# A change to a kernel

A Trainium2 kernel in raw Bass. Each change is traced through the code before it is run; then its result is given, and at the end why.

## The inputs

The reference program's inputs, by name, type and shape:

~~~text
x: float32 [4, 512, 128]
ctx_1024: float32 [4, 154, 128]
L0_attn_W_in: float32 [576, 128]
L0_attn_dw_weight: float32 [256, 4]
L0_attn_dw_bias: float32 [256]
L0_attn_W_bc: float32 [4096, 256]
L0_attn_W_out: float32 [128, 256]
L0_attn_skip: float32 [256]
L0_attn_A_log: float32 [32, 32]
L0_attn_dt_bias: float32 [32]
L0_xattn_Wq: float32 [128, 128]
L0_xattn_bq: float32 [128]
L0_xattn_Wk: float32 [128, 128]
L0_xattn_bk: float32 [128]
L0_xattn_Wv: float32 [128, 128]
L0_xattn_bv: float32 [128]
L0_ffn_gate_w: float32 [15, 128]
L0_ffn_fc1_w: float32 [15, 256, 128]
L0_ffn_fc1_b: float32 [15, 256]
L0_ffn_geglu_mult: float32 [15, 128]
L0_ffn_fc2_w: float32 [15, 128, 128]
L0_ffn_fc2_b: float32 [15, 128]
L0_ffn_s_fc1_w: float32 [512, 128]
L0_ffn_s_fc1_b: float32 [512]
L0_ffn_s_geglu_mult: float32 [256]
L0_ffn_s_fc2_w: float32 [128, 256]
L0_ffn_s_fc2_b: float32 [128]
~~~

## The kernel

This version passes the check below. Parts that the changes do not touch are left out, as marked.

~~~python
import concourse.bass as bass
from concourse import mybir
from contextlib import ExitStack
B, T, D = 4, 512, 128
DI, H, NS, DH, KW = 256, 32, 32, 8, 4
L = 32
NC = T // L
HG = 4
G = H // HG
UG = 4
U = G // UG
UT = UG * T
TT = T // 128
CT = 128 // L
S = 154
# ... lines 16 to 22 left out
BZ, BX, CZ, CX = range(4)
ORDER = [E, E + 1] + list(range(E))
AHEAD = ((UG,), (UG + 1,), (UG + 2, UG + 3), ())
HEAD = [("val", 0), ("val", 1), ("dt",), ("kd",), ("ut", 0), ("ut", 1)]
# ... lines 27 to 29 left out
REC_STEPS = 3 + 4 * (L - 1)
# ... lines 31 to 34 left out
MAIN_STEPS = 10
# ... lines 36 to 48 left out
def ring_orders():
    act = [("dtb", g) for g in range(UG)]
    dve = [("c", g) for g in range(UG)]
    for u in range(U):
        act += [("bc", u * UG + s, c) for s in range(u, UG) for c in range(4)]
        dve += [("dtn", 2 * u)] + [("rn", u * UG, c) for c in (BX, CZ, CX, BZ)]
        act += [("ub", u, c) for c in range(CT)]
        for s in range(UG):
# ... lines 57 to 60 left out
            if s + 1 < UG:
                dve += [("rn", g + 1, c) for c in (BX, CZ, CX, BZ)]
# ... lines 63 to 71 left out
def build(nc, xT, x, ctxT, WinT, Wbc, WoutT, skip, A_log, dtb, cw, cb, Wq, bq, Wk, bk, Wv, bv,
# ... lines 73 to 78 left out
    AX = mybir.AxisListType.X
    ctx = ExitStack()
    with ctx:
# ... lines 82 to 96 left out
        causal_sb = sb("causal_sb", 128, L)
        chunk_sb = sb("chunk_sb", 128, T)
        own_sb = sb("own_sb", 128, HG + 1)
# ... lines 100 to 113 left out
        NT = sb("NT", 128, 4, G * T)
        coef = sb("coef", 128, 2, G * T)
        dt_rep = sb("dt_rep", 128, G * T)
        winv = sb("winv", 128, G * T)
# ... lines 118 to 120 left out
        u_tok = sb("u_tok", 128, TT, DI)
        prod = sb("prod", 128, 2, 2, T)
        nag = sb("nag", 128, 2, T)
        dt_parts = sb("dt_parts", 128, T, dtype=bf16)
        c_parts = sb("c_parts", 128, T, dtype=bf16)
        rn = sb("rn", 128, T)
        rn_parts = sb("rn_parts", 128, 2, T, dtype=bf16)
        dX = sb("dX", 128, NC, 2, UG, DH)
        ctx_sb = sb("ctx_sb", 128, S)
        phi = sb("phi", 128, 4, G * NC)
        xres = sb("xres", 128, TT, D)
        stats = sb("stats", 128, TT, 6)
        mv = sb("mv", 128, TT, 2)
        rstd = sb("rstd", 128, TT)
# ... lines 135 to 143 stand in the diff
        v_pad = NT[:, 3, 0:2 * (T + 3)].rearrange("p (h t) -> p h t", h=2)
        log_p = NT[:, 3, 3 * T:4 * T]
        rest = NT[:, 3, UT:UT + T]
        x_next = NT[:, 1, T:2 * T]
        sq = nag
        gm = winv
        def u_bd(u):
            return dt_rep[:, u * UT:(u + 1) * UT].rearrange("p (c t m) -> p c t m", c=CT, t=TT)
        def um(g):
            return coef[:, 0, g * T:(g + 1) * T].rearrange("p (t c m) -> p t c m", t=TT, c=CT)
        def kT(u):
            return coef[:, 1, u * UT:(u + 1) * UT].rearrange("p (s c t k) -> p s c t k", s=2, c=2, t=TT)
        wide = raw_sb[:, :, :, :].rearrange("p s c t -> p (s c t)")
        su = wide[:, 0:1024].rearrange("p (t i) -> p t i", t=TT)
        sg = wide[:, 1024:2048].rearrange("p (t i) -> p t i", t=TT)
        yf = wide[:, 2048:3072].rearrange("p (t i) -> p t i", t=TT)
        yfT = wide[:, 3072:4096].rearrange("p (j k t) -> p j k t", j=2, k=2)
        def raw(g):
            u, s = divmod(g, UG)
            if s < 2:
                return raw_sb[:, s]
            if u == 0:
                return NT[:, s, UT:2 * UT].rearrange("p (c t) -> p c t", c=4)
            return coef[:, s - 2, 0:UT].rearrange("p (c t) -> p c t", c=4)
        NTf = NT[:, :, :].rearrange("p a t -> p (a t)")
# ... lines 169 to 174 left out
        coeff = coef[:, :, :].rearrange("p a t -> p (a t)")
# ... lines 176 to 216 left out
        v_free = sig("v_free")
        pads = sig("pads")
        pad_zeros = sig("pad_zeros")
# ... lines 220 to 225 left out
        sq_done = sig("sq_done")
        rec_steps = sig("rec_steps")
        sums_done = sig("sums_done")
        inv_done = sig("inv_done")
        norm_acc = sig("norm_acc")
        norm_root = sig("norm_root")
        rn_steps = sig("rn_steps")
        pool_main = sig("pool_main")
        main_steps = sig("main_steps")
        phi_done = sig("phi_done")
        um_done = sig("um_done")
        dx_psum = sig("dx_psum")
# ... lines 238 to 242 left out
        y_done = sig("y_done")
# ... lines 244 to 283 left out
        v_at = {k: i for i, k in enumerate(dve_ring)}
        def a_bank(key):
            return P[a_at[key] % 2]
        def v_bank(key):
            return P[2 + v_at[key] % 2]
        def grp(g):
            return slice(g * T, (g + 1) * T)
        def layer_norm(dve, steps, root, src, dst):
            if made(steps):
                dve.wait_ge(steps, made(steps))
            for t in range(TT):
                dve.bn_stats(stats[:, t, :], src[:, t, :]).then_inc(steps, one(steps))
            dve.wait_ge(steps, made(steps))
            for t in range(TT):
                dve.bn_aggr(mv[:, t, :], stats[:, t, :]).then_inc(steps, one(steps))
            dve.wait_ge(root, 1)
            dve.reciprocal(rstd[:, :], rstd[:, :]).then_inc(steps, one(steps))
            dve.wait_ge(steps, made(steps))
            for t in range(TT):
                dve.tensor_scalar(dst[:, t, :], src[:, t, :], mv[:, t, 0:1], rstd[:, t:t + 1],
                                           ALU.subtract, ALU.mult).then_inc(steps, one(steps))
        def split(dve, steps, parts, value, residue):
            dve.wait_ge(steps, made(steps))
            dve.tensor_copy(parts, value).then_inc(steps, one(steps))
            dve.wait_ge(steps, made(steps))
            dve.tensor_tensor(residue, value, parts, ALU.subtract).then_inc(steps, one(steps))
            dve.wait_ge(steps, made(steps))
            dve.tensor_copy(parts[64:128], residue[64:128]).then_inc(steps, one(steps))
            dve.wait_ge(steps, made(steps))
            dve.tensor_tensor(parts[96:128], residue[96:128], parts[96:128],
                              ALU.subtract).then_inc(steps, one(steps))
# ... lines 315 to 333 left out
        def head_drain(act, at, i):
# ... lines 335 to 340 left out
            else:
                act.activation(v_pad[:, i, 3:3 + T], P[k % 2][:, :], ACT.Copy).then_inc(a_free, 1)
# ... lines 343 to 346 left out
        def head_u(act, at, j):
            k = at[("ut", j)]
            act.wait_ge(a_full, k + 1)
            act.activation(u_tok[:, 2 * j:2 * j + 2, :].rearrange("p t i -> p (t i)"), P[k % 2][:, :],
                           ACT.Copy).then_inc(a_free, 1)
        def head_conv(dve, at, k):
            if k == 0:
                dve.wait_ge(a_free, at[("val", 1)] + 1)
                dve.wait_ge(pad_zeros, 1)
            for h in range(2):
                if made(conv_steps) > 1:
                    dve.wait_ge(conv_steps, made(conv_steps) - 1)
                if k == 0:
                    ins = dve.tensor_scalar(conv[:, h, :], v_pad[:, h, 0:T], cw_sb[:, h, 0:1],
                                            cb_sb[:, h:h + 1], ALU.mult, ALU.add)
                else:
                    ins = dve.scalar_tensor_tensor(
                        out=conv[:, h, :], in0=v_pad[:, h, k:k + T], scalar=cw_sb[:, h, k:k + 1],
                        in1=conv[:, h, :], op0=ALU.mult, op1=ALU.add)
                ins.then_inc(conv_steps, one(conv_steps))
        def head_dt_start(dve, at):
# ... lines 368 to 370 left out
            dve.tensor_scalar(log_p, exp_dt, -1.0 / LOG_TERMS * (-1) ** LOG_TERMS, None,
                                          ALU.mult).then_inc(dt_steps, one(dt_steps))
        def head_log(dve, k):
            dve.wait_ge(dt_steps, made(dt_steps))
            dve.scalar_tensor_tensor(
                out=log_p, in0=log_p, scalar=(1.0 if k % 2 else -1.0) / k, in1=exp_dt,
                op0=ALU.add, op1=ALU.mult).then_inc(dt_steps, one(dt_steps))
# ... lines 378 to 382 left out
        def head_c_parts(dve, at):
            dve.wait_ge(a_free, at[("kd",)] + 1)
            dve.scalar_tensor_tensor(out=log_p, in0=sig_k, scalar=K_MAX, in1=exp_dt,
                                     op0=ALU.mult, op1=ALU.mult).then_inc(dt_steps, one(dt_steps))
# ... lines 387 to 390 left out
        CONSTS = [(onehot_sb, onehot), (tiled_sb, tiled_eye), (causal_sb, causal),
                  (chunk_sb, chunk_on), (own_sb, own_head), (gw_sb, gwT), (bv_sb, bv)]
        a_in = prodf[:, 0:G]
# ... lines 394 to 397 left out
        first = {key: i for i, key in enumerate(HEAD)}
        with nc.Block() as block:
# ... lines 400 to 420 left out
            def _(pool):
                pool.memset(v_pad[:, :, 0:3], 0.0).then_inc(pad_zeros, 1)
                pool.memset(ones_sb[:, :], 1.0).then_inc(prep_pool, 1)
            @block.tensor
            def _(pe):
                for i in range(4):
                    head_product(pe, first, i, loads=6)
                for j in range(2):
                    head_transposes(pe, first, j)
            @block.vector
            def _(dve):
                for k in range(KW):
                    head_conv(dve, first, k)
                head_dt_start(dve, first)
# ... lines 435 to 437 left out
                head_c_parts(dve, first)
# ... lines 439 to 444 left out
                dve.tensor_scalar(neg_a[:, :], neg_a[:, :], -1.0, None, ALU.mult).then_inc(prep_dve, 1)
            @block.scalar
            def _(act):
                for i in range(4):
                    head_drain(act, first, i)
                head_silu(act)
                for j in range(2):
                    head_u(act, first, j)
# ... lines 453 to 456 left out
        with nc.Fori(0, B) as b:
            with nc.Block() as block:
                @block.sync
                def _(sp):
# ... lines 461 to 470 left out
                    sp.wait_ge(y_done, NC)
# ... lines 472 to 474 left out
                def _(pe):
# ... lines 476 to 480 left out
                    def ring_v(key, weights, moving):
                        k = v_at[key]
                        if k >= 2:
                            pe.wait_ge(v_free, k - 1)
# ... lines 485 to 497 left out
                    def norm_sum(u, n):
                        s, c = divmod(n, 4)
                        off = 124 - (c * 8 + s % 2 * HG)
                        pe.wait_ge(sq_done, 4 * UG * u + n + 1)
                        if u and n == 0:
                            pe.wait_ge(dx_done, 2 * HG * UG * u)
                        pe.matmul(P[4 + n // 8][:, :], onehot_sb[:, off:off + 128], sq[:, n % 2, :],
                                  start=(n % 8 == 0), stop=(n % 8 == 7)).then_inc(norm_acc, 1)
                    def u_blocks(u):
                        for c in range(CT):
                            k = a_at[("ub", u, c)]
                            pe.wait_ge(a_free, k - 1)
                            pe.matmul(P[k % 2][:, :].rearrange("p (t m) -> p t m", t=TT),
                                      tiled_sb[32 * c:32 * c + 32, :],
                                      u_tok[32 * c:32 * c + 32, :, u * 128:u * 128 + 128],
                                      start=True, stop=True).then_inc(a_full, 1)
                    def rn_cast(g):
                        pe.wait_ge(rn_steps, RN_STEPS * (g // 2 + 1))
                        for c in (BX, CZ, CX, BZ):
                            pick = (g % 2 * 4 + c) * 128
                            ring_v(("rn", g, c), rn_pick_sb[:, pick:pick + 128],
                                   rn_parts[:, g // 2 % 2, :])
                    def dt_rows_of(p):
                        ring_v(("dtn", p), dt_rows_sb[:, p * 128:p * 128 + 128], dt_parts[:, :])
                    def kt(g):
                        pe.wait_ge(main_steps, MAIN_STEPS * (g + 1))
                        for j in range(2):
                            o = a_bank(("kt", g, j))
                            pe.wait_ge(a_free, a_at[("kt", g, j)] - 1)
                            for t in range(TT):
                                last = pe.transpose(
                                    o[:, t * 128:t * 128 + 128],
                                    NT[:, 2 + j, g * T + t * 128:g * T + t * 128 + 128], eye_sb[:, :])
                            last.then_inc(a_full, 1)
                    def attend(g):
                        o = v_bank(("g", g))
                        pe.wait_ge(v_free, v_at[("g", g)] - 1)
                        for ch in range(NC):
                            s = slice(g * T + ch * L, g * T + ch * L + L)
                            for j in range(2):
                                for h in range(HG):
                                    r = slice(32 * h, 32 * h + 32)
                                    last = pe.matmul(o[r, ch * L:ch * L + L], NT[r, 2 + j, s], NT[r, j, s],
                                                     start=(j == 0), stop=(j == 1))
                        last.then_inc(v_full, 1)
                    def chunk_inputs(g):
                        pe.wait_ge(a_free, a_at[("kt", g, 1)] + 1)
                        pe.wait_ge(um_done, g + 1)
                        if g % UG == 0:
                            pe.wait_ge(norm_root, 2 * (g // UG + 1))
                        else:
                            pe.wait_ge(dx_done, 2 * HG * g)
                        for j in range(2):
                            for t in range(TT):
                                last = pe.matmul(P[4 + j][:, t * 128:t * 128 + 128],
                                                 kT(g // UG)[:, g % 2, j, t, :],
                                                 um(g)[:, t, :, :].rearrange("p c m -> p (c m)"),
                                                 start=True, stop=True)
                            last.then_inc(dx_psum, 1)
                    def outputs(u, ch):
                        t, c = divmod(ch, CT)
                        o = P[6 + t // 2]
                        if ch == 0:
                            pe.wait_ge(v_free, v_at[("g", u * UG + UG - 1)] + 1)
                        elif u == 0:
                            pe.wait_ge(xbd_done, HG * ch)
                        else:
                            pe.wait_ge(xbd_last, ch)
                        for m in range(UG):
                            g = u * UG + m
                            col = (t % 2) * DI + g * 32
                            oo = o[32 * c:32 * c + 32, col:col + 32]
                            s = slice(g * T + ch * L, g * T + ch * L + L)
                            last = pe.matmul(oo, gm[:, s], u_bd(u)[:, c, t, m * 32:m * 32 + 32],
                                             start=True, stop=(ch == 0))
                            if ch:
# ... lines 574 to 580 stand in the diff
                        k = a_at[("gate", j)]
                        pe.wait_ge(x_loaded, 32)
                        pe.wait_ge(a_free, k - 1)
                        for t in (2 * j, 2 * j + 1):
                            last = pe.matmul(P[k % 2][:, (t % 2) * DI:(t % 2 + 1) * DI],
                                             x_in[:, t * 128:t * 128 + 128], win_sb[:, 0:DI],
                                             start=True, stop=True)
                        last.then_inc(a_full, 1)
                    for u in range(U):
                        for n in range(4 * UG):
                            if u == 0:
                                bc(n // 4, n % 4)
                            elif n < 4 * (UG - 1):
                                bc(UG + 1 + n // 4, n % 4)
                            if n >= 1:
                                norm_sum(u, n - 1)
                            if u:
# ... lines 598 to 604 stand in the diff
                            g = u * UG + s
                            kt(g)
                            if s == 1:
                                chunk_inputs(g)
                                if u == 0:
                                    bc(UG, 2)
                            if s + 1 < UG:
                                rn_cast(g + 1)
                            if s != 1:
                                chunk_inputs(g)
                            if s == 2 and u == 0:
                                bc(UG, 3)
                            for k in AHEAD[s] if u == 0 else ():
# ... lines 618 to 630 left out
                    def keys():
                        pe.wait_ge(dx_done, 2 * HG * G)
# ... lines 633 to 650 left out
                    def mix(j):
                        pe.wait_ge(yft_done, j + 1)
                        pe.wait_ge(v_free, len(dve_ring))
# ... lines 654 to 671 left out
                    for ch in range(8, 12):
                        outputs(U - 1, ch)
# ... lines 674 to 685 left out
                def _(act):
# ... lines 687 to 689 left out
                    def drain_dt(g):
                        act.wait_ge(a_full, a_at[("dtb", g)] + 1)
                        act.activation(coef[:, 0, grp(g)], a_bank(("dtb", g))[:, :], ACT.Copy,
                                       scale=neg_a[:, g:g + 1]).then_inc(na_done, 1)
                        act.activation(dt_rep[:, grp(g)], a_bank(("dtb", g))[:, :],
# ... lines 695 to 702 left out
                    def drain_bc(g, c):
                        act.wait_ge(a_full, a_at[("bc", g, c)] + 1)
                        if g == UG:
                            act.wait_ge(main_steps, MAIN_STEPS)
                        if g < UG:
                            squares(g, c, a_bank(("bc", g, c))[:, :])
                        act.activation(raw(g)[:, c, :], a_bank(("bc", g, c))[:, :],
                                       ACT.Copy).then_inc(a_free, 1)
                    def drain_gate(j):
                        act.wait_ge(a_full, a_at[("gate", j)] + 1)
                        act.wait_ge(main_steps, MAIN_STEPS * (UG + 1))
                        act.activation(sg[:, 2 * j:2 * j + 2, :].rearrange("p t i -> p (t i)"),
                                       a_bank(("gate", j))[:, :], ACT.Silu).then_inc(a_free, 1)
                    def drain_dx(g):
                        for j in range(2):
                            act.wait_ge(dx_psum, 2 * g + j + 1)
                            if g == UG:
                                act.wait_ge(state_steps, STATE_STEPS * (NC - 1))
                            for h in range(HG):
                                r = slice(32 * h, 32 * h + 32)
                                act.activation(
                                    dX[r, :, j, g % UG, :],
                                    P[4 + j][r, :].rearrange("p (n h d) -> p n h d", h=HG, d=DH)[:, :, h, :],
                                    ACT.Copy).then_inc(dx_done, 1)
                    def spread(ch):
                        act.wait_ge(state_steps, STATE_STEPS * ch)
                        if ch >= 2:
# ... lines 730 to 737 stand in the diff
                            act.wait_ge(sums_done, g + 1)
                            act.activation(winv[:, grp(g)], winv[:, grp(g)], ACT.Exp,
                                           scale=-1.0).then_inc(inv_done, 1)
                    def own_blocks(u):
                        for c in range(CT):
                            act.wait_ge(a_full, a_at[("ub", u, c)] + 1)
                            for h in range(HG):
                                act.activation(
                                    u_bd(u)[:, c].rearrange("p t (m h d) -> p (t m) h d", h=HG, d=DH)[:, :, h, :],
                                    a_bank(("ub", u, c))[:, :].rearrange(
                                        "p (m h d) -> p m h d", h=HG, d=DH)[:, :, h, :],
                                    ACT.Copy, scale=own_sb[:, h:h + 1]).then_inc(a_free if h == HG - 1 else ub_part, 1)
                    def norm_roots(p):
# ... lines 751 to 753 left out
                        act.activation(rn[:, :], P[4 + p % 2][:, :], ACT.Sqrt).then_inc(norm_root, 1)
                    def logs(u):
                        for g in range(u * UG, (u + 1) * UG):
                            act.wait_ge(w_steps, 2 * (g + 1))
                            act.activation(winv[:, grp(g)], winv[:, grp(g)], ACT.Ln).then_inc(lnw_done, 1)
                    for u in range(U):
                        if u:
                            act.wait_ge(main_steps, MAIN_STEPS * UG)
                            act.wait_ge(dx_psum, 2 * UG)
                        for n in range(4 * UG):
                            if u == 0:
                                drain_bc(n // 4, n % 4)
                            else:
# ... lines 767 to 769 left out
                                squares(UG + n // 4, n % 4, raw(UG + n // 4)[:, n % 4, :])
# ... lines 771 to 776 left out
                            if u and n + 1 < NC:
                                spread(n + 1)
                        norm_roots(2 * u + 1)
                        act.wait_ge(rec_steps, REC_STEPS * (u + 1))
                        own_blocks(u)
                        for g in range(u * UG, (u + 1) * UG):
                            if g % UG >= 2:
                                act.wait_ge(dx_psum, 2 * (g - 1))
# ... lines 785 to 790 left out
                            for k in AHEAD[g] if u == 0 else ():
                                drain_dt(k)
                                drain(("c", k), coef[:, 1, grp(k)], a_bank(("c", k))[:, :], ACT.Copy)
# ... lines 794 to 822 left out
                @block.gpsimd
                def _(pool):
                    pool.memset(NT[:, ZZ, 0:UT:L], 1.0).then_inc(pads, 1)
                    pool.memset(NT[:, ZZ, UT::L], 1.0).then_inc(pads, 1)
                    def find_w(g):
                        pool.wait_ge(a_free, a_at[("dtb", g)] + 1)
                        pool.wait_ge(na_done, g + 1)
                        pool.tensor_tensor(winv[:, grp(g)], dt_rep[:, grp(g)], coef[:, 0, grp(g)],
                                           ALU.mult).then_inc(w_steps, 1)
                        if g < UG:
                            pool.wait_ge(v_free, v_at[("c", g)] + 1)
                        else:
                            pool.wait_ge(a_free, a_at[("c", g)] + 1)
# ... lines 836 to 841 stand in the diff
                            "p (a j) (g c) -> p a j g c", a=2, g=UG)
# ... lines 843 to 861 stand in the diff
                            if ch >= 2 and u == 0:
# ... lines 863 to 900 stand in the diff
                            find_w((u + 2) * UG - 1)
                        states(u)
                @block.vector
                def _(dve):
                    def drain_c(g):
                        dve.wait_ge(v_full, v_at[("c", g)] + 1)
                        dve.tensor_copy(coef[:, 1, grp(g)], v_bank(("c", g))[:, :]).then_inc(v_free, one(v_free))
                    for g in range(UG):
                        drain_c(g)
                    def products(u):
                        lo, hi, M = u * UT, (u + 1) * UT, UG * NC
                        if u == 0:
                            dve.wait_ge(a_free, a_at[("dtb", UG - 1)] + 1)
                            dve.wait_ge(na_done, UG)
                            dve.wait_ge(v_free, made(v_free))
                            dve.wait_ge(pads, 2)
                        else:
                            dve.wait_ge(a_free, a_at[("c", G - 1)] + 1)
                            dve.wait_ge(na_done, G)
                            dve.wait_ge(main_steps, made(main_steps))
                        dve.tensor_copy(NT[:, ZS, lo:hi:L], coef[:, 0, lo:hi:L]).then_inc(rec_steps, one(rec_steps))
                        dve.tensor_copy(NT[:, SZ, lo:hi:L], dt_rep[:, lo:hi:L]).then_inc(rec_steps, one(rec_steps))
                        dve.tensor_copy(NT[:, SS, lo:hi:L], coef[:, 1, lo:hi:L]).then_inc(rec_steps, one(rec_steps))
                        for t in range(1, L):
                            dve.wait_ge(rec_steps, made(rec_steps) - (1 if t > 1 else 0))
                            dve.tensor_tensor(
                                step_b[:, t % 2], NT[:, 0:2, lo + t - 1:hi:L],
                                dt_rep[:, lo + t:hi:L].unsqueeze(1).to_broadcast([128, 2, M]),
                                ALU.mult).then_inc(rec_steps, one(rec_steps))
                            dve.wait_ge(rec_steps, made(rec_steps) - 1)
                            dve.tensor_tensor(
                                step_a,
                                NT[:, 2:4, lo + t - 1:hi:L].unsqueeze(1).to_broadcast([128, 2, 2, M]),
                                coef[:, :, lo + t:hi:L].unsqueeze(2).to_broadcast([128, 2, 2, M]),
                                ALU.mult).then_inc(rec_steps, one(rec_steps))
                            dve.wait_ge(rec_steps, made(rec_steps))
                            dve.tensor_tensor(NT[:, 0:2, lo + t:hi:L], NT[:, 0:2, lo + t - 1:hi:L],
                                              step_a[:, 0], ALU.add).then_inc(rec_steps, one(rec_steps))
                            dve.tensor_tensor(NT[:, 2:4, lo + t:hi:L], step_b[:, t % 2], step_a[:, 1],
                                              ALU.add).then_inc(rec_steps, one(rec_steps))
# ... lines 941 to 944 left out
                            if t in SCAN_AT:
                                g = u * UG + SCAN_AT.index(t)
                                dve.wait_ge(lnw_done, g + 1)
                                dve.tensor_tensor_scan(winv[:, grp(g)], chunk_sb[:, :], winv[:, grp(g)],
                                                       0.0, ALU.mult, ALU.add).then_inc(sums_done, 1)
                        assert made(rec_steps) == REC_STEPS * (u + 1)
                    def inverse_norms(p):
                        dve.wait_ge(norm_root, p + 1)
                        dve.tensor_scalar(rn[:, :], rn[:, :], EPS_NORM, None, ALU.add).then_inc(rn_steps, one(rn_steps))
                        dve.wait_ge(rn_steps, made(rn_steps))
                        dve.reciprocal(rn[:, :], rn[:, :]).then_inc(rn_steps, one(rn_steps))
                        dve.wait_ge(rn_steps, made(rn_steps))
                        dve.wait_ge(v_full, v_at[("dtn", p)] + 1)
                        dve.scalar_tensor_tensor(
                            out=rn[:, :], in0=v_bank(("dtn", p))[:, :], scalar=own_sb[:, HG:HG + 1],
                            in1=rn[:, :], op0=ALU.add, op1=ALU.mult).then_inc(v_free, one(v_free))
                        dve.wait_ge(v_free, made(v_free))
                        split(dve, rn_steps, rn_parts[:, p % 2, :], rn[:, :], rn[:, :])
                        assert made(rn_steps) == RN_STEPS * (p + 1)
                    def normalise(g):
                        for c in (BX, CZ, CX, BZ):
                            dve.wait_ge(a_free, a_at[("bc", g, c)] + 1)
                            dve.wait_ge(v_full, v_at[("rn", g, c)] + 1)
                            dve.tensor_tensor(raw(g)[:, c, :], raw(g)[:, c, :],
                                              v_bank(("rn", g, c))[:, :], ALU.mult).then_inc(v_free, one(v_free))
                    def plane(p, g):
                        return NT[:, p, grp(g)]
                    def before(a):
                        return a.rearrange("p (c t) -> p c t", t=L)[:, :, 0:L - 1]
                    def after(a):
                        return a.rearrange("p (c t) -> p c t", t=L)[:, :, 1:L]
                    def q_kappa(g):
                        r = raw(g)
                        dve.wait_ge(pool_main, 3 * g + 1)
                        dve.wait_ge(v_free, made(v_free))
                        dve.tensor_tensor(r[:, BZ, :], r[:, BZ, :], nag[:, g % 2, :],
                                                        ALU.subtract).then_inc(main_steps, one(main_steps))
                        dve.tensor_tensor(after(prod[:, 0, 1, :]), before(plane(ZZ, g)),
                                                        after(r[:, BX, :]), ALU.mult).then_inc(main_steps, one(main_steps))
                        if made(main_steps) > 1:
                            dve.wait_ge(main_steps, made(main_steps) - 1)
                        dve.tensor_tensor(after(prod[:, 1, 0, :]), before(plane(ZS, g)),
                                                        after(r[:, BX, :]), ALU.mult).then_inc(main_steps, one(main_steps))
                        if made(main_steps) > 1:
                            dve.wait_ge(main_steps, made(main_steps) - 1)
                        dve.tensor_tensor(after(prod[:, 0, 0, :]), before(plane(SS, g)),
                                                        after(r[:, BZ, :]), ALU.mult).then_inc(main_steps, one(main_steps))
                        if made(main_steps) > 1:
                            dve.wait_ge(main_steps, made(main_steps) - 1)
                        dve.tensor_tensor(after(prod[:, 1, 1, :]), before(plane(SZ, g)),
                                                        after(r[:, BZ, :]), ALU.mult).then_inc(main_steps, one(main_steps))
                        dve.wait_ge(pool_main, 3 * g + 3)
                        dve.wait_ge(phi_done, g + 1)
                        if made(main_steps) > 1:
                            dve.wait_ge(main_steps, made(main_steps) - 1)
                        dve.tensor_tensor(
                            NT[:, 0:2, grp(g)], NT[:, 0:2, grp(g)],
                            r[:, CZ, :].unsqueeze(1).to_broadcast([128, 2, T]), ALU.mult).then_inc(main_steps, one(main_steps))
                        if made(main_steps) > 1:
                            dve.wait_ge(main_steps, made(main_steps) - 1)
                        dve.tensor_tensor(
                            NT[:, 2:4, grp(g)], NT[:, 2:4, grp(g)],
                            r[:, CX, :].unsqueeze(1).to_broadcast([128, 2, T]), ALU.mult).then_inc(main_steps, one(main_steps))
                        dve.wait_ge(main_steps, made(main_steps))
                        dve.tensor_tensor(NT[:, 0:2, grp(g)], NT[:, 0:2, grp(g)],
                                                        NT[:, 2:4, grp(g)], ALU.add).then_inc(main_steps, one(main_steps))
                        dve.wait_ge(main_steps, made(main_steps))
                        kv = NT[:, 2:4, grp(g)].rearrange("p j (c t) -> p j c t", t=L)
                        pv = prod[:, :, :, :].rearrange("p s j (c t) -> p s j c t", t=L)
                        dve.tensor_tensor(kv[:, :, :, 1:L], pv[:, 0, :, :, 1:L],
                                                        pv[:, 1, :, :, 1:L], ALU.subtract).then_inc(main_steps, one(main_steps))
                        dve.tensor_copy(kv[:, :, :, 0],
                                                      r[:, 0:2, :].rearrange("p j (c t) -> p j c t", t=L)[:, :, :, 0]).then_inc(main_steps, one(main_steps))
                        assert made(main_steps) == MAIN_STEPS * (g + 1)
                    def mask(g):
                        dve.wait_ge(v_full, v_at[("g", g)] + 1)
                        dve.tensor_tensor(
                            gm[:, grp(g)].rearrange("p (c t) -> p c t", t=L),
                            v_bank(("g", g))[:, :].rearrange("p (c t) -> p c t", t=L),
                            causal_sb[:, :].unsqueeze(1).to_broadcast([128, NC, L]), ALU.mult).then_inc(v_free, one(v_free))
                    for u in range(U):
                        products(u)
# ... lines 1027 to 1034 stand in the diff
                            q_kappa(g0 + s)
                            if s > 0:
                                mask(g0 + s - 1)
                            if s == 1:
                                inverse_norms(2 * u + 1)
                            if s + 1 < UG:
                                normalise(g0 + s + 1)
                        if u:
                            mask(g0 + UG - 1)
                    dve.wait_ge(main_steps, made(main_steps))
                    dve.tensor_tensor(su, u_tok[:, :, :],
                                      skip_sb[:, :].unsqueeze(1).to_broadcast([128, TT, DI]),
                                      ALU.mult).then_inc(su_done, 1)
                    def gated(j):
                        dve.wait_ge(a_free, a_at[("gate", j)] + 1)
                        dve.wait_ge(y_done, (U - 1) * NC + 8 * (j + 1))
                        dve.tensor_tensor(
                            yf[:, 2 * j:2 * j + 2, :].rearrange("p t i -> p (t i)"), P[6 + j][:, :],
                            su[:, 2 * j:2 * j + 2, :].rearrange("p t i -> p (t i)"),
                            ALU.add).then_inc(yf_steps, one(yf_steps))
                        dve.wait_ge(yf_steps, made(yf_steps))
                        dve.tensor_tensor(yf[:, 2 * j:2 * j + 2, :], yf[:, 2 * j:2 * j + 2, :],
                                          sg[:, 2 * j:2 * j + 2, :], ALU.mult).then_inc(yf_steps, one(yf_steps))
                    def residual(j):
                        dve.wait_ge(mix_full, j + 1)
                        dve.tensor_tensor(
                            xres[:, 2 * j:2 * j + 2, :], xres[:, 2 * j:2 * j + 2, :],
                            P[2 + j][:, 0:2 * D].rearrange("p (t d) -> p t d", t=2),
                            ALU.add).then_inc(ln_steps, one(ln_steps))
                    for ch in range(1, NC):
                        dve.wait_ge(state_steps, STATE_STEPS * (NC - 1 + ch))
# ... lines 1066 to 1073 stand in the diff
                        if 3 <= ch < 3 + KW:
                            head_conv(dve, a_at, ch - 3)
                        if ch == 10:
                            gated(0)
                    residual(0)
                    gated(1)
                    residual(1)
                    layer_norm(dve, ln_steps, ln_root, xres, xres)
            with nc.Block() as block:
                @block.sync
                def _(sp):
                    sp.dma_start(fb_sb, fcol).then_inc(ffn_in, 16)
                    sp.dma_start(fcb_sb[0:E + 1, :], fc2b).then_inc(ffn_in, 16)
# ... lines 1087 to 1093 left out
                def _(pool):
                    pool.wait_ge(ffn_in, 64)
                    for e in range(NE):
                        pool.tensor_scalar(fc2_sb[:, e, :], fc2_raw[:, e, :], fb_sb[:, e, 2:3], 1.0,
                                                     ALU.mult, ALU.mult).then_inc(scaled, 1)
# ... lines 1099 to 1213 left out
                def _(dve):
# ... lines 1215 to 1224 left out
                    for t in range(TT):
                        dve.scalar_tensor_tensor(
                            out=xres[:, t, :], in0=P[0][:, t * 128:t * 128 + 128], scalar=rsum[:, t:t + 1],
                            in1=xres[:, t, :], op0=ALU.mult, op1=ALU.add).then_inc(x_steps, one(x_steps))
# ... lines 1229 to 1237 left out
                    dve.tensor_tensor(score, score, grec.unsqueeze(2).to_broadcast([128, TT, E]),
                                               ALU.mult).then_inc(route, one(route))
# ... lines 1240 to 1251 left out
                    dve.scalar_tensor_tensor(out=comb[:, :, 0:E], in0=left, scalar=0.0, in1=score,
                                                      op0=ALU.is_lt, op1=ALU.mult).then_inc(route, one(route))
                    dve.wait_ge(route, made(route))
                    dve.tensor_tensor(comb[:, :, 0:E], comb[:, :, 0:E],
                                               topsum.unsqueeze(2).to_broadcast([128, TT, E]), ALU.mult).then_inc(route, one(route))
                    assert made(route) == ROUTE_STEPS
                    dve.wait_ge(route, made(route))
                    def glu(i):
# ... lines 1260 to 1262 left out
                        dve.scalar_tensor_tensor(
                            out=act_a[:, i % 2, :], in0=P[6 + i % 2][:, :], scalar=fb_sb[:, e, 1:2],
                            in1=ga[:, i % 2, :], op0=ALU.add, op1=ALU.mult).then_inc(glu_done, 1)
                    def add_up(e):
                        dve.wait_ge(e_full, e + 1)
                        for t in range(TT):
                            if t == 0:
                                dve.wait_ge(acc_steps, made(acc_steps))
                            dve.scalar_tensor_tensor(
                                out=acc[:, t, :], in0=P[e % 2][:, t * 128:t * 128 + 128],
                                scalar=comb[:, t, e:e + 1], in1=acc[:, t, :], op0=ALU.mult, op1=ALU.add).then_inc(acc_steps, one(acc_steps))
# ... lines 1274 to 1298 left out
def kernel(**inputs):
# ... lines 1300 to 1313 left out
    pick = (np.arange(2)[:, None, None] * HG + np.arange(4)[None, :, None] * 8 + part // NS).reshape(-1)
    f = np.float32
    data = {
# ... lines 1317 to 1321 left out
        "Wbc": a["L0_attn_W_bc"].reshape(G, HG, 4, NS, 2, 128).transpose(0, 5, 2, 4, 1, 3)
# ... lines 1323 to 1345 left out
        "tiled_eye": (part[:, None] % L == part[None, :] % L).astype(f),
        "causal": (np.arange(L)[None, :] >= part[:, None] % L).astype(f),
        "chunk_on": np.tile((np.arange(T) % L != 0).astype(f), (128, 1)),
        "own_head": np.concatenate([part[:, None] // NS == np.arange(HG)[None, :],
# ... lines 1350 to 1361 left out
~~~

## The check

Each version is built for the chip and then run in the instruction-level simulator with its race detector on. The run must end, and the outputs must be finite and agree with the reference within bounds. A version can fail by a data race, a semaphore race, a deadlock, NaN or inf, wrong values, a read of memory that it has not written, or a refusal by the build. The simulator fills memory that was never written with NaN and refuses most reads of bytes that still belong to an earlier tile. The race detector takes semaphore waits and drains, with what follows from them, as order. Queue order serves between TensorE's matmuls and transposes, except in the row-tile case below; on another engine it does not order a compute instruction's write after an earlier compute instruction's read, whatever the distance. It also counts as data races, when nothing orders them, two engines on one PSUM bank and 32-partition quadrant, reads included; two matmuls from different row tiles of one tiling mode into one bank and quadrant; and two Pool instructions in which different Q7 cores both read or both write the same 16 partitions, the cores being counted from each operand's start partition. A wait on an engine's compute instruction covers its earlier compute instructions. Most reads of SBUF or PSUM bytes last written under another tensor's name are refused, padding included.

## Change 1, to the kernel above

~~~diff
--- before.py
+++ after.py
@@ -135,9 +135,15 @@
         prodf = prod[:, :, :, :].rearrange("p a b t -> p (a b t)")
         step_a = prodf[:, 0:256].rearrange("p (r j m) -> p r j m", r=2, j=2)
         step_b = prodf[:, 256:512].rearrange("p (s j m) -> p s j m", s=2, j=2)
-        x_bd = prodf[:, 512:1024].rearrange("p (s m) -> p s m", s=2)
-        X = prodf[:, 1024:1152].rearrange("p (s j m) -> p s j m", s=2, j=2)
-        st = prodf[:, 1152:1344].rearrange("p (s j m) -> p s j m", s=3, j=2)
+        def chain(u, first, end, steps):
+            room = NT[:, 2, first:end] if u == 0 else prodf[:, 512 + first:512 + end]
+            return room.rearrange("p (s m) -> p s m", s=steps)
+        def x_bd(u):
+            return chain(u, 0, 512, 2)
+        def X(u):
+            return chain(u, 512, 640, 2).rearrange("p s (j m) -> p s j m", j=2)
+        def st(u):
+            return chain(u, 640, 832, 3).rearrange("p s (j m) -> p s j m", j=2)
         conv = NT[:, 2, 0:2 * T].rearrange("p (h t) -> p h t", h=2)
         exp_dt = NT[:, 2, 2 * T:3 * T]
         sig_k = NT[:, 2, 3 * T:4 * T]
@@ -574,7 +580,7 @@
                                 for j in range(2):
                                     last = pe.matmul(
                                         oo, NT[:, j, s],
-                                        x_bd[:, ch % 2, (j * UG + m) * 32:(j * UG + m) * 32 + 32],
+                                        x_bd(u)[:, ch % 2, (j * UG + m) * 32:(j * UG + m) * 32 + 32],
                                         start=False, stop=(j == 1))
                         last.then_inc(y_done, 1)
                     def gate(j):
@@ -598,7 +604,10 @@
                                 outputs(u - 1, n)
                             if n == 9:
                                 dt_rows_of(2 * u)
-                        rn_cast(u * UG)
+                            if u and n == 13:
+                                rn_cast(UG)
+                        if u == 0:
+                            rn_cast(0)
                         norm_sum(u, 4 * UG - 1)
                         u_blocks(u)
                         for s in range(UG):
@@ -730,8 +739,8 @@
                             act.wait_ge(y_done, ch - 1)
                         for h in range(HG):
                             act.activation(
-                                x_bd[:, ch % 2].rearrange("p (m h d) -> p m h d", h=HG, d=DH)[:, :, h, :],
-                                X[:, ch % 2].rearrange("p j (g d) -> p (j g) d", d=DH),
+                                x_bd(0)[:, ch % 2].rearrange("p (m h d) -> p m h d", h=HG, d=DH)[:, :, h, :],
+                                X(0)[:, ch % 2].rearrange("p j (g d) -> p (j g) d", d=DH),
                                 ACT.Copy, scale=own_sb[:, h:h + 1]).then_inc(xbd_done, 1)
                     def inverses(first, end):
                         for g in range(first, end):
@@ -836,6 +845,31 @@
                         pool.wait_ge(w_steps, 2 * g + 1)
                         pool.tensor_tensor(winv[:, grp(g)], coef[:, 1, grp(g)], winv[:, grp(g)],
                                            ALU.subtract).then_inc(w_steps, 1)
+                    def prepare(g):
+                        r = raw(g)
+                        pool.wait_ge(v_free, v_at[("rn", g, BX)] + 1)
+                        if g >= 2:
+                            pool.wait_ge(main_steps, MAIN_STEPS * (g - 1))
+                        pool.tensor_tensor(nag[:, g % 2, :], coef[:, 0, grp(g)], r[:, BX, :],
+                                           ALU.mult).then_inc(pool_main, 1)
+                        for c in (CZ, CX):
+                            pool.wait_ge(v_free, v_at[("rn", g, c)] + 1)
+                            pool.tensor_tensor(r[:, c, :], r[:, c, :], winv[:, grp(g)],
+                                               ALU.mult).then_inc(pool_main, 1)
+                        pool.wait_ge(pool_main, 3 * g + 2)
+                        pool.tensor_tensor(
+                            um(g), u_tok[:, :, g * 32:g * 32 + 32].unsqueeze(2)
+                            .to_broadcast([128, TT, CT, 32]),
+                            own_sb[:, 0:HG].unsqueeze(1).unsqueeze(3).to_broadcast([128, TT, CT, 32]),
+                            ALU.mult).then_inc(um_done, 1)
+                    def transitions(u):
+                        pool.wait_ge(rec_steps, REC_STEPS * (u + 1))
+                        for g in range(u * UG, (u + 1) * UG):
+                            pool.wait_ge(inv_done, g + 1)
+                            pool.tensor_tensor(
+                                phi[:, :, g * NC:(g + 1) * NC], NT[:, :, g * T + L - 1:(g + 1) * T:L],
+                                winv[:, g * T + L - 1:(g + 1) * T:L].unsqueeze(1)
+                                .to_broadcast([128, 4, NC]), ALU.mult).then_inc(phi_done, 1)
                     def states(u):
                         pool.wait_ge(dx_done, 2 * HG * UG * (u + 1))
                         phv = phi[:, :, u * UG * NC:(u + 1) * UG * NC].rearrange(
@@ -843,19 +877,21 @@
                         for ch in range(NC - 1):
                             if ch == 0:
                                 pool.wait_ge(main_steps, MAIN_STEPS * UG * (u + 1))
+                                if u == 0:
+                                    pool.wait_ge(v_free, v_at[("g", 1)] + 1)
                                 pool.tensor_copy(
-                                    st[:, 0], dX[:, 0].rearrange("p j g d -> p j (g d)")).then_inc(
+                                    st(u)[:, 0], dX[:, 0].rearrange("p j g d -> p j (g d)")).then_inc(
                                         state_steps, one(state_steps))
                             else:
                                 pool.wait_ge(state_steps, made(state_steps))
                                 pool.tensor_tensor(
-                                    st[:, 0], X[:, ch % 2], dX[:, ch].rearrange("p j g d -> p j (g d)"),
+                                    st(u)[:, 0], X(u)[:, ch % 2], dX[:, ch].rearrange("p j g d -> p j (g d)"),
                                     ALU.add).then_inc(state_steps, one(state_steps))
                             pool.wait_ge(state_steps, made(state_steps))
                             pool.tensor_tensor(
-                                st[:, 1:3].rearrange("p j a (g d) -> p a j g d", g=UG),
+                                st(u)[:, 1:3].rearrange("p j a (g d) -> p a j g d", g=UG),
                                 phv[:, :, :, :, ch].unsqueeze(4).to_broadcast([128, 2, 2, UG, DH]),
-                                st[:, 0].rearrange("p j (g d) -> p j g d", g=UG).unsqueeze(1)
+                                st(u)[:, 0].rearrange("p j (g d) -> p j g d", g=UG).unsqueeze(1)
                                 .to_broadcast([128, 2, 2, UG, DH]), ALU.mult).then_inc(
                                     state_steps, one(state_steps))
                             pool.wait_ge(state_steps, made(state_steps))
@@ -863,38 +899,23 @@
                                 pool.wait_ge(xbd_done, HG * (ch - 1))
                             elif ch >= 2:
                                 pool.wait_ge(xbd_last, ch - 1)
-                            pool.tensor_tensor(X[:, (ch + 1) % 2], st[:, 1], st[:, 2],
+                            pool.tensor_tensor(X(u)[:, (ch + 1) % 2], st(u)[:, 1], st(u)[:, 2],
                                                ALU.add).then_inc(state_steps, one(state_steps))
+                            if u == 0 and ch == 11:
+                                transitions(1)
+                            if u == 0 and ch == 13:
+                                prepare(UG)
                     for g in range(UG):
                         find_w(g)
                     for u in range(U):
-                        pool.wait_ge(rec_steps, REC_STEPS * (u + 1))
-                        for g in range(u * UG, (u + 1) * UG):
-                            pool.wait_ge(inv_done, g + 1)
-                            pool.tensor_tensor(
-                                phi[:, :, g * NC:(g + 1) * NC], NT[:, :, g * T + L - 1:(g + 1) * T:L],
-                                winv[:, g * T + L - 1:(g + 1) * T:L].unsqueeze(1)
-                                .to_broadcast([128, 4, NC]), ALU.mult).then_inc(phi_done, 1)
+                        if u == 0:
+                            transitions(0)
                         if u == 1:
                             pool.wait_ge(dx_psum, 2 * UG)
                             pool.memset(v_pad[:, :, 0:3], 0.0).then_inc(pad_zeros, 1)
                         for g in range(u * UG, (u + 1) * UG):
-                            r = raw(g)
-                            pool.wait_ge(v_free, v_at[("rn", g, BX)] + 1)
-                            if g >= 2:
-                                pool.wait_ge(main_steps, MAIN_STEPS * (g - 1))
-                            pool.tensor_tensor(nag[:, g % 2, :], coef[:, 0, grp(g)], r[:, BX, :],
-                                               ALU.mult).then_inc(pool_main, 1)
-                            for c in (CZ, CX):
-                                pool.wait_ge(v_free, v_at[("rn", g, c)] + 1)
-                                pool.tensor_tensor(r[:, c, :], r[:, c, :], winv[:, grp(g)],
-                                                   ALU.mult).then_inc(pool_main, 1)
-                            pool.wait_ge(pool_main, 3 * g + 2)
-                            pool.tensor_tensor(
-                                um(g), u_tok[:, :, g * 32:g * 32 + 32].unsqueeze(2)
-                                .to_broadcast([128, TT, CT, 32]),
-                                own_sb[:, 0:HG].unsqueeze(1).unsqueeze(3).to_broadcast([128, TT, CT, 32]),
-                                ALU.mult).then_inc(um_done, 1)
+                            if g != UG:
+                                prepare(g)
                             if u + 1 < U and g % UG:
                                 find_w(g - 1 + UG)
                         if u + 1 < U:
@@ -1027,8 +1048,6 @@
                         dve.wait_ge(rec_steps, made(rec_steps))
                         g0 = u * UG
                         normalise(g0)
-                        if u:
-                            dve.wait_ge(y_done, NC * u)
                         for s in range(UG):
                             if s or u:
                                 dve.wait_ge(main_steps, made(main_steps))
@@ -1066,8 +1085,8 @@
                         if ch >= 2:
                             dve.wait_ge(y_done, NC + ch - 1)
                         dve.tensor_tensor(
-                            x_bd[:, ch % 2].rearrange("p (m h d) -> p m h d", h=HG, d=DH),
-                            X[:, ch % 2].rearrange("p j (g d) -> p (j g) d", d=DH).unsqueeze(2)
+                            x_bd(1)[:, ch % 2].rearrange("p (m h d) -> p m h d", h=HG, d=DH),
+                            X(1)[:, ch % 2].rearrange("p j (g d) -> p (j g) d", d=DH).unsqueeze(2)
                             .to_broadcast([128, 2 * UG, HG, DH]),
                             own_sb[:, 0:HG].unsqueeze(1).unsqueeze(3).to_broadcast([128, 2 * UG, HG, DH]),
                             ALU.mult).then_inc(xbd_last, 1)
~~~

### Trace

1. The hunks, in order.
- `x_bd`, `X`, `st` become functions of u. For u=0 they are `NT[:, 2, 0:832]`; for u=1 they stay at `prodf[:, 512:1344]`.
- `outputs` reads `x_bd(u)`.
- PE: `rn_cast(UG)` moves into the n loop at n=13. `rn_cast(0)` stays after its loop.
- ACT `spread` uses `x_bd(0)` and `X(0)`.
- Pool: `prepare` and `transitions` become functions. In `states(0)`, `transitions(1)` runs after ch=11 and `prepare(UG)` after ch=13. A wait on `v_free` for ("g", 1) is added at ch=0.
- DVE: the wait `y_done >= NC*u` before the u=1 groups is removed.
- DVE's last loop uses `x_bd(1)` and `X(1)`.

2. Sizes. `chain(0, 0, 512)` reshaped with s=2 gives 256 columns per step. X is 128 columns, 2 steps of 2x32. st is 192 columns, 3 steps of 2x32. These match the old shapes. Plane 2 of `NT` has 4096 columns, so the range is in bounds, and no new memory is allocated.

3. Does the u=0 chain overwrite live data? `NT[:, 2, 0:832]` holds plane 2 of groups 0 and 1.
- Writers: `q_kappa(0)` and `q_kappa(1)`, covered by `wait_ge(main_steps, MAIN_STEPS * UG * (u + 1))`.
- Reader `kt`: covered by `wait_ge(dx_done, 2 * HG * UG * (u + 1))`, since `chunk_inputs(1)` needs the drained `kt`.
- Readers `attend(0)` and `attend(1)`: covered by the added `v_free` wait, because `mask(1)` follows their matmuls.
- `transitions(0)` read the planes before `q_kappa`, which waits on `phi_done`.

The added wait supplies exactly the missing order.

4. Is anything else placed in plane 2? `raw(2)` is `NT[:, 2, UT:2*UT]`, which is disjoint. `conv` is `NT[:, 2, 0:1024]`, written by `head_conv` when ch is 3 to 6 in DVE's last loop. That code has already waited on `y_done, NC + ch - 1`, and those outputs follow every `outputs(0, ...)` on PE. The chain for u=0 is dead by then.

5. What did the removed `y_done >= 16` wait protect? `q_kappa(4)` writes all of `prod`, where the u=0 chain used to live. That chain now lies in `NT`. `states(1)` writes `prodf` only after `MAIN_STEPS * 8`, so after every `q_kappa`. For `prod` the removal is sound.

6. Does `transitions(1)` inside `states(0)` hang? It needs `rec_steps >= 2*REC_STEPS` and `inv_done` up to 8. Pool has posted 36 state steps at that point (three per chunk), so ACT can finish `spread(12)` at n=11 and reach n=12. The ACT call sites of `inverses` and `logs` are left out; a hang cannot be shown from the printed lines.

7. Does `prepare(4)` inside `states(0)` hang? It waits for `normalise(4)`, which needs `rn_cast(4)` at PE n=13. That follows `outputs(0, 13)`, which needs `xbd_done >= 52`, so `spread(13)`, so 39 state steps (through ch=12). Pool reaches `prepare(4)` after 42. DVE no longer waits on `y_done` there. For this chain no cycle shows.

8. Which bytes does `prepare(4)` write? `nag[:, g % 2, :]` is `nag[:, 0, :]`. The declarations say `sq = nag`, and `norm_sum(u, n)` has `sq[:, n % 2, :]` as its moving operand. Every even n of u=1 therefore uses the same bytes. Is the last even one, n=14, finished before Pool's write?

9. PE order for u=1. Trip n issues `norm_sum(1, n-1)`, then `outputs(0, n)`, then at n=13 `rn_cast(4)`.
- n=13: `norm_sum(12)`, `outputs(0, 13)`, `rn_cast(4)`.
- n=14: `norm_sum(13)`, `outputs(0, 14)`.
- n=15: `norm_sum(14)`, `outputs(0, 15)`.

Before the change `rn_cast(4)` came after trip 15, hence after `norm_sum(14)`. The wait on `v_free` for ("rn", 4, BX) then carried the release of `nag[:, 0]`. Now it covers only up to `norm_sum(12)`.

10. ACT order. Trip n=13 ends with `spread(14)`, which waits for 42 state steps. Trip n=14 then runs `squares(7, 2, ...)`, producing the operand that `norm_sum(14)` takes from `sq[:, 0]`. Its next block is `spread(15)`, waiting for 45 steps. Pool posts step 42 at the end of ch=13 and goes directly into `prepare(4)`; steps 43 to 45 come afterwards. So square 14 is released by the same step that precedes Pool's write.

11. Does any wait in `prepare(4)` close this?
- `v_free` for rn BX: closes `norm_sum(12)` only, by step 9.
- `main_steps >= MAIN_STEPS * 3`: met in u=0.
- The later `v_free` and `pool_main` waits come after the `nag` write.

None depends on square 14 or on `norm_sum(14)`.

12. Could the left-out ACT lines instead put square 14 after `prepare(4)`? In the passing version `rn_cast(4)` followed `norm_sum(14)`, which needs `sq_done` from square 14, and `prepare(4)` needed `rn_cast(4)`. An ACT wait for `prepare(4)` or `q_kappa(4)` there would have deadlocked, and these ACT lines are not in the diff. So no such wait exists. `norm_sum(14)` is also not held behind the `q_kappa(4)` read of `nag[:, 0]`. Pool's write is unordered against ACT's write and PE's read of `sq[:, 0]`.

13. The remaining accesses of `prepare(4)`. Its CZ and CX products follow `normalise(4)`. `um(4)` writes `coef[:, 0, grp(4)]` after `wait_ge(pool_main, 3 * g + 2)`, which covers the `nag` read. Products of u=1 have ended by the `rec_steps` wait in `transitions(1)`. These close.

14. Weighing. The relocated chain and the dropped `y_done` wait hold up. Moving `rn_cast(4)` ahead of the last norm sums, together with the early `prepare(4)`, leaves `nag[:, 0]` shared by Pool, ACT and PE without order. Even when timing would give right values, the missing order is present on every schedule, so the detector should report a data race; wrong norms or a wrong `q_kappa(4)` would only be a consequence. A hang through the unseen `inverses` call sites is the lesser possibility.

Verdict before the run: it fails with a data race (chance of passing: 5 in 100).

### Result

The version failed with a data race.

~~~text
RaceCondition: Single-core race (core 0)
WRITE(nag) without proper synchronization with prior op WRITE(nag) which is Activation instruction #223, but this WRITE is only synchronized with Activation instructions through #217.
Prior Instruction I-2618 : ACT Activation wait:S[norm_acc]>=29 out=[dt.float32@nag_set:[[1024, 128], [1, 512]]] in=[dt.float32@coef_set+5120:[[8192, 128], [1, 512]], 0, 1, 0] func=ActivationFunctionType.Square  update:S[sq_done]++1
Current Instruction I-2949 :  PL TensorTensor wait:S[main_steps]>=30 out=[dt.float32@nag_set:[[1024, 128], [1, 512]]] in=[dt.float32@coef_set+2048:[[8192, 128], [1, 512]], dt.float32@raw_sb_set+512:[[4096, 128], [1, 512]]] op=AluOpType.mult  update:S[pool_main]++1
~~~

## Trying a fix

Steps 8 to 12 found this fault. ACT #223 (I-2618) is square 14 of u=1, and Pool's I-2949 is the `nag` product of `prepare(UG)`, covered only through #217. Pool must first wait for `norm_sum(1, 14)`, which is `norm_acc` 4 * UG + 15 = 31.

~~~diff
--- before.py
+++ after.py
@@ -851,4 +851,6 @@
                         if g >= 2:
                             pool.wait_ge(main_steps, MAIN_STEPS * (g - 1))
+                        if g == UG:
+                            pool.wait_ge(norm_acc, 8 * UG - 1)
                         pool.tensor_tensor(nag[:, g % 2, :], coef[:, 0, grp(g)], r[:, BX, :],
                                            ALU.mult).then_inc(pool_main, 1)
~~~

Count 31 follows PE's last read of `sq[:, 0]`, and that read follows square 14, so both engines are ordered before Pool's write. The new risk is a hang: `norm_sum(1, 14)` stands before `outputs(0, 15)` and needs `spread(14)`, hence 42 state steps, all posted by then. DVE's `normalise(4)` needs nothing from the waiting Pool. A second race hidden behind this one is possible, but the printed accesses show none. Chance of passing: 88 in 100.

The patched version passed the check.

The run confirms that `norm_acc` >= 31 orders the write and adds no hang; the patched version was not run on a chip. The wait cures the fault, and one count less would miss `norm_sum(1, 14)`. It keeps every move of change 1, but gives up the overlap of that product with square 14, and holds Pool's steps 43 to 45 behind it. A separate buffer for group 4's product would be another place to mend.

## Why change 1 failed

The deciding rule is in the Trainium skill's architecture overview: engines run independently unless a semaphore orders them, and unsynchronised access to the same memory is a real hazard. Before the change, `rn_cast(u * UG)` stood after the n loop, so the `v_free` wait for ("rn", 4, BX) carried the order after the last read of `sq[:, 0]`. A chip could thus overwrite a square before PE reads it, or `nag` before DVE does.

The trace in hindsight. The forecast was right, by the real cause. Steps 9 to 11 decided it, and they hold. Step 3 is wrong that the added `v_free` wait supplies the missing order: `main_steps` >= 40 comes from the end of `q_kappa(3)`, which opens with `dve.wait_ge(v_free, made(v_free))` after `mask(1)`, so Pool's `main_steps` wait already covers `attend(0)` and `attend(1)` and the added wait is redundant. The chain is still ordered. One more detail is inexact: step 5 says `q_kappa(4)` writes all of `prod`, but its four products write through `after`, which skips the first column of each chunk; the step's conclusion does not rest on that.

Step 6 left a hang open because the `inverses` and `logs` call sites are left out. Pool reached the `nag` write of `prepare(4)`, which follows `transitions(1)`, and the patched version ran to its end with that call still after ch=11, so that doubt is settled. Step 12 also concerned left-out ACT lines, but argued from the passing kernel; the patched version bears it out, since Pool there waits for `norm_sum(14)` before the write and the run still ends. The moved chain and the dropped `y_done` wait of steps 3 to 5 stand unaltered in the patched version, which passes with them.

To carry over. When work is hoisted ahead of the end of a loop, list every alias of each buffer it writes, and recount which loop trips its remaining waits still cover.
